# A change to a kernel

A Trainium2 kernel in raw Bass. Each change is traced through the code before it is run; then its result is given, and at the end why.

## The inputs

From the reference program:

~~~python
kernel_name = 'mk_flamingo_gated_d2_seqx_r4_91dbd7'
~~~

The reference program's inputs, by name, type and shape:

~~~text
x: float32 [2, 1024, 256]
ctx_1024: float32 [2, 77, 256]
g_xattn: float32 [2]
g_ffn: float32 [2]
L0_xattn_Wq: float32 [256, 256]
L0_xattn_bq: float32 [256]
L0_xattn_Wk: float32 [256, 256]
L0_xattn_bk: float32 [256]
L0_xattn_Wv: float32 [256, 256]
L0_xattn_bv: float32 [256]
L0_xattn_Wo: float32 [256, 256]
L0_xattn_bo: float32 [256]
L0_ffn_Wr: float32 [256, 8]
L0_ffn_br: float32 [8]
L0_ffn_W1: float32 [8, 256, 1024]
L0_ffn_b1: float32 [8, 1024]
L0_ffn_W2: float32 [8, 1024, 256]
L0_ffn_b2: float32 [8, 256]
L1_xattn_Wq: float32 [256, 256]
L1_xattn_bq: float32 [256]
L1_xattn_Wk: float32 [256, 256]
L1_xattn_bk: float32 [256]
L1_xattn_Wv: float32 [256, 256]
L1_xattn_bv: float32 [256]
L1_xattn_Wo: float32 [256, 256]
L1_xattn_bo: float32 [256]
L1_ffn_router_weight: float32 [8, 256]
L1_ffn_router_bias: float32 [8]
L1_ffn_gate_up_proj: float32 [8, 1024, 256]
L1_ffn_gate_up_proj_bias: float32 [8, 1024]
L1_ffn_down_proj: float32 [8, 256, 512]
L1_ffn_down_proj_bias: float32 [8, 256]
~~~

## The kernel

This version passes the check below. Parts that the changes do not touch are left out, as marked.

~~~python
from contextlib import ExitStack
import numpy as np
import concourse.bass as bass
from concourse import mybir
F32 = mybir.dt.float32
R32 = mybir.dt.float32r
I32 = mybir.dt.int32
U32 = mybir.dt.uint32
ALU = mybir.AluOpType
ACT = mybir.ActivationFunctionType
AX = mybir.AxisListType
P = 128
LAYERS = 2
B, SEQ, D = 2, 1024, 256
N = B * SEQ
NT = N // P
KD = D // P
H, DH, S = 16, 16, 77
HC = P // DH
SC = 512
FLAT = H * S
NCH = -(-FLAT // P)
# ... lines 23 to 25 left out
E = 8
TOPK = (2, 4)
# ... lines 28 to 30 left out
MT = tuple(N * k // P + E - 1 for k in TOPK)
IDLE = E - 1
SPARE = (E + IDLE) * P
ROW = D + E
# ... lines 35 to 38 left out
GROUPS = ((0, 4), (4, 8), (8, NCH))
def first_head(c):
    return c * P // S
def build_program(nc, a):
    with ExitStack() as ctx:
        def sb(name, shape, dt=F32):
            return ctx.enter_context(nc.sbuf_tensor(name, shape, dt))
        def sem(name):
            return ctx.enter_context(nc.semaphore(name))
# ... lines 48 to 54 left out
        ident = sb("ident", [P, P])
        tri = sb("tri", [P, P])
        ones = sb("ones", [P, P])
# ... lines 58 to 82 left out
        bo = sb("bo", [P, LAYERS, D])
        br = sb("br", [P, LAYERS, E])
# ... lines 85 to 92 left out
        xt = sb("xt", [P, 4, D])
        x2 = sb("x2", [P, 4, D + 4])
        rows = sb("rows", [P, 4, ROW])
        xn = sb("xn", [P, 2, D])
# ... lines 97 to 100 left out
        probs = sb("probs", [P, 2, NCH * P])
        probsT = sb("probsT", [P, NCH * P])
        top = sb("top", [P, H])
        rden = sb("rden", [P, H])
        ob = sb("ob", [P, D])
        oT = sb("oT", [P, D])
        xg = sb("xg", [P, 2, D])
        x2T = sb("x2T", [P, D])
        st1, mv1, rs1 = sb("st1", [P, 6]), sb("mv1", [P, 2]), sb("rs1", [P, 2])
        st2, mv2, rs2 = sb("st2", [P, 6]), sb("mv2", [P, 2]), sb("rs2", [P, 2])
        logits = sb("logits", [P, E])
# ... lines 112 to 117 left out
        mask = sb("mask", [P, 2, E])
        seen = sb("seen", [P, 2, E])
        slots = sb("slots", [P, E])
# ... lines 121 to 123 left out
        ysb = sb("ysb", [P, 2, 4, D])
# ... lines 125 to 142 left out
        sig_s = probsT[:, 0:512]
        GH = SC // 2
        hT_hi = sb("hT_hi", [P, WIDE], R32)
        hT_lo = sb("hT_lo", [P, WIDE], R32)
# ... lines 147 to 154 stand in the diff
            "p (a b) -> p a b", b=d)
        tab_f = row_of(1, 0, max(MT))
        tab = sb("tab", [1, TAB, max(MT)], I32)
# ... lines 158 to 168 left out
        ps = ctx.enter_context(nc.psum_tensor("ps", [P, 8, SC], F32))
        (params_loaded, wkv_loaded, consts_made, small_made, gates_ready, bo_scaled,
         wq_hi_done, wq_lo_done, kT_ready, kT_done, kT_hi_done, kT_lo_done, keys_done, v_ready,
         v_done, v_stored, v_flat, v_blocks_done) = [sem(n) for n in (
# ... lines 173 to 176 left out
        x_loaded = [sem(f"x_loaded{r}") for r in range(4)]
        (stats1, moments1, var1, rstd1, xn_done, xnT_ready, xT_hi_done, xT_lo_done, q_ready,
# ... lines 179 to 182 left out
         code_done, seen_done, count_ready, slots_done, slot_k_done, slot_f_done, slot_done) = [
            sem(n) for n in (
# ... lines 185 to 193 left out
        x2_stored = [sem(f"x2_stored{r}") for r in range(4)]
        scattered = [sem(f"scattered{r}") for r in range(4)]
        (total_ready, seen_zero, table_step, table_ready, zeros_stored, gates_passed) = [
            sem(n) for n in ("total_ready", "seen_zero", "table_step", "table_ready",
                             "zeros_stored", "gates_passed")]
        results_loaded = [sem(f"results_loaded{r}") for r in range(2)]
        (below_done, expw_done, rsum_done, share_done, added) = [sem(n) for n in (
            "below_done", "expw_done", "rsum_done", "share_done", "added")]
        out_stored = [sem(f"out_stored{r}") for r in range(4)]
# ... lines 203 to 209 stand in the diff
                "y_at_done", "mT_ready", "mT_hi_done", "mT_lo_done", "hid_ready", "hid_dve",
                "hid_act", "gate_done", "sig_done", "up_done", "glu_done", "glu_hid", "hT_ready",
                "hT_hi_done", "hT_lo_done", "y_ready", "y_done")]
        def need(eng, s, count):
            if isinstance(count, int) and count <= 0:
                return
            eng.wait_ge(s, count)
        def gate(eng, s, count):
            if isinstance(count, int) and count <= 0:
                return
# ... lines 220 to 239 stand in the diff
                return None
            return Tile(j, s - lag)
# ... lines 242 to 264 stand in the diff
        MBASE = [0, MT[0]]
        HBASE = [0, KH[0] // 4 * MT[0]]
# ... lines 267 to 273 left out
        SCORE_BANK, PT_BANK = 2, 5
# ... lines 275 to 281 left out
        def _(sp):
# ... lines 283 to 295 left out
            def values(l):
                whole = FLAT // P
                for b in range(B):
                    n = l * B + b
                    sp.wait_ge(v_done, n + 1)
                    sp.dma_start(flat_values[l, b].rearrange("h s d -> s h d"),
                                 vals[:, :, :]).then_inc(v_stored, 16)
                    sp.wait_ge(v_stored, 16 * (n + 1))
# ... lines 304 to 307 left out
                    sp.dma_start(flat_v[0:FLAT - whole * P, whole, :],
                                 src[whole * P:FLAT]).then_inc(v_flat, 16)
            def load_results(t, cl):
                K = TOPK[cl]
                gate(sp, added, adds(cl, t.at - 1) if cl or t.c > 1 or t.at is not t.c else 0)
                sp.dma_start(x2in[:, t.par, :], tile_of(attended[cl][bass.ds(t.at, 1)])
                             ).then_inc(results_loaded[t.par], 16)
                src = results[cl][SPARE:].rearrange("(k t p) d -> t p k d", k=K, p=P)
# ... lines 316 to 323 stand in the diff
                for e in range(E):
                    c = sp.value_load(cnt_i[0:1, e:e + 1], min_val=0, max_val=N)
                    sp.dma_start(dispatched[l][bass.ds(c + e * REGION, P), :],
# ... lines 327 to 334 stand in the diff
                    before = MBASE[l] if isinstance(t.at, int) and t.at < 4 \
                        else t.at + (MBASE[l] - 3)
                    gate(sp, mT_ready, before)
                    gate(sp, y_at_done, before)
# ... lines 339 to 342 left out
                loops = (MT[l] - 4) // 4
                with sp.Fori(0, loops) as j:
                    for u in range(4):
                        load(Tile(j, 4 + u))
                for t in range(4 + 4 * loops, MT[l]):
# ... lines 348 to 354 stand in the diff
                sp.dma_start(split_bias[part].rearrange("e n -> (e n)").rearrange(
                    "(p n) -> p n", p=P), t[:, :].bitcast(F32)).then_inc(bias_stored, 16)
            with sp.Fori(0, NT // 4 - 1) as j:
                for u in range(4):
                    t = Tile(j, 4 + u)
                    gate(sp, x2_done, t.at - 3)
                    sp.dma_start(xt[:, t.slot, :], tile_of(x_tiles[bass.ds(t.at, 1)])
                                 ).then_inc(x_loaded[t.slot], 16)
# ... lines 363 to 386 left out
            for r in range(4):
                sp.wait_ge(out_stored[r], 16 * (NT // 4))
        @block.gpsimd
        def _(pool):
# ... lines 391 to 396 left out
            def load_raw(e):
                pool.dma_start(raw[:, :], tile_of(a["weights"][bass.ds(e, 1)])
                               ).then_inc(raw_loaded, 16)
            def split(slot, e):
                pool.dma_start(w_bias[:, slot, :].bitcast(F32), split_bias[:, bass.ds(e, 1), :]
                               .rearrange("h a n -> h (a n)")).then_inc(bias_loaded, 16)
                gate(pool, raw_loaded, (e + 1) * 16)
                pool.tensor_scalar(w_hi[:, slot, :], raw[:, :], 1.0, 1.0, ALU.mult,
                                   ALU.mult).then_inc(hi_done, 1)
                gate(pool, hi_done, e + 1)
                pool.tensor_tensor(w_lo[:, slot, :], raw[:, :], w_hi[:, slot, :].bitcast(F32),
                                   ALU.subtract).then_inc(split_done, 1)
# ... lines 409 to 455 left out
            for k, s in enumerate(scattered + y_scattered):
                pool.dma_start(idle_part(k), idle_rows[:, :]).then_inc(s, HEAD_START)
            pool.wait_ge(params_loaded, 16 * 8)
            pool.tensor_scalar(b_hi[:, :], braw[:, :], 1.0, 1.0, ALU.mult,
                               ALU.mult).then_inc(bias_split, 1)
            pool.wait_ge(bias_split, 1)
            pool.tensor_tensor(b_lo[:, :], braw[:, :], b_hi[:, :].bitcast(F32),
# ... lines 463 to 491 stand in the diff
                        gate(pool, code_done, T + 1)
                        gate(pool, rows_done, T + 1)
                        for k in range(TOPK[l]):
                            pool.indirect_dma_start(
                                out=dispatched[l], out_offset=bass.IndirectOffsetOnAxis(
# ... lines 497 to 502 stand in the diff
                    if t := row_tile(l, j, s, 2):
                        G = t.at + MBASE[l]
                        gate(pool, y_at_done, G + 1)
# ... lines 506 to 514 stand in the diff
                            tab[0:1, n, bass.ds(t.at, 1)], min_val=lo, max_val=hi)
                        flags = [read(SPLIT0, 0, 1), read(SPLIT1, 0, 1)]
                        nxt = read(NEXT, 1, LAYERS * E - 1)
                        after = read(LOAD, 2, LAYERS * E - 1)
                        for slot in range(2):
                            with pool.If(flags[slot]):
                                split(slot, nxt)
                                gate(pool, split_done, nxt + 1)
# ... lines 523 to 533 stand in the diff
            pool.wait_ge(table_ready, 1)
# ... lines 535 to 541 left out
            pool.wait_ge(raw_loaded, 16 * (LAYERS * E + 1))
        @block.scalar
        def _(act):
            for r in range(4):
                act.sem_inc(x2_stored[r], HEAD_START)
            act.wait_ge(params_loaded, 16 * 8)
            act.activation(tgates[:, :], gates[:, :], ACT.Tanh).then_inc(gates_ready, 1)
            act.activation(wq_hi[:, :, :, :], wq[:, :, :, :], ACT.Copy).then_inc(wq_hi_done, 1)
# ... lines 550 to 553 left out
            def combine_weights(at, cl):
                C = at + NT * cl
                need(act, share_done, C)
                need(act, rsum_done, C)
                need(act, below_done, C + 1)
# ... lines 559 to 584 stand in the diff
                            act.activation(q_hi[:, c, :], ps[:, 1, c * P:(c + 1) * P],
# ... lines 586 to 606 stand in the diff
                        need(act, x2_done, T + 1)
                        need(act, best_kept, T + 1)
                        act.dma_start(tile_of(attended[l][bass.ds(Z.at, 1)]), x2[:, Z.slot, :]
                                      ).then_inc(x2_stored[Z.slot], 16)
                attention_steps(act, step)
            def experts(l):
                halves = KH[l] // 4
                def row_part(t):
                    need(act, hid_ready, (t.at + MBASE[l]) * 2)
                    need(act, mT_ready, t.at + MBASE[l] + 1)
                    act.activation(xT_hi[:, :], ps[:, 0, 0:D], ACT.Copy).then_inc(mT_hi_done, 1)
# ... lines 618 to 627 stand in the diff
                            need(act, hT_ready, h_t.at * halves + (HBASE[l] + h + 1))
                            act.activation(hT_hi[:, h * SC:(h + 1) * SC], ps[:, 3 + h, :],
                                           ACT.Copy).then_inc(hT_hi_done, 1)
                    if t and l == 0:
                        need(act, hT_ready, t.at * 2)
                        need(act, hid_ready, t.at * 2 + 2)
                        act.activation(hid[:, SC:WIDE], ps[:, 2, :], ACT.Relu
                                       ).then_inc(hid_act, 1)
                    if t and l == 1:
                        need(act, glu_hid, t.at * 2)
                        for h in range(2):
                            half = slice(h * GH, (h + 1) * GH)
                            need(act, gate_done, t.at * 2 + (h + 1))
                            act.activation(sig_s[:, half], gate_s[:, half], ACT.Sigmoid,
                                           scale=1.702).then_inc(sig_done, 1)
                    if n:
                        row_part(n)
# ... lines 645 to 653 left out
        def _(dve):
# ... lines 655 to 698 left out
            def combine(t, cl):
                K, C = TOPK[cl], t.at + NT * cl
# ... lines 701 to 711 left out
                for k in range(K):
                    if k:
                        dve.wait_ge(added, adds(cl, t.at) + k)
                    prev = xt[:, t.slot, :] if k else x2in[:, t.par, 0:D]
                    dve.scalar_tensor_tensor(
                        out=xt[:, t.slot, :], in0=ysb[:, t.par, k, :], scalar=share[:, k:k + 1],
                        in1=prev, op0=ALU.mult, op1=ALU.add).then_inc(added, 1)
            def attention(l):
                K = TOPK[l]
                def first_moments(A):
                    T = A.at + NT * l
                    if l == 0:
                        need(dve, x_loaded[A.slot], (A.quad + 1) * 16)
                    else:
                        combine(A, 0)
# ... lines 727 to 732 stand in the diff
                    a_cols, n_a = HPB * S, full * HPB
                    banks = ps[:, SCORE_BANK:SCORE_BANK + full, 0:a_cols].rearrange(
                        "p b (h s) -> p b h s", h=HPB)
                    last = ps[:, SCORE_BANK + full, 0:rest * S].rearrange(
                        "p (h s) -> p h s", h=rest)
                    top_a = top[:, 0:n_a].rearrange("p (b h) -> p b h", b=full)
                    need(dve, scores_ready, T + 1)
                    dve.tensor_reduce(top_a, banks, AX.X, ALU.max).then_inc(max_done, 1)
                    dve.tensor_reduce(top[:, n_a:H], last, AX.X, ALU.max).then_inc(max_done, 1)
                    need(dve, pT_ready, T * 3 - 3)
                    need(dve, max_done, T * 2 + 2)
                    dve.tensor_tensor(
                        probs[:, Q.par, 0:n_a * S].rearrange("p (b h s) -> p b h s", b=full,
                                                             h=HPB),
                        banks, over(top_a, 3, S), ALU.subtract
                    ).then_inc(shifted_part, 1)
                    dve.tensor_tensor(
                        probs[:, Q.par, n_a * S:FLAT].rearrange("p (h s) -> p h s", h=rest),
                        last, over(top[:, n_a:H], 2, S), ALU.subtract
                    ).then_inc(shifted, 1)
                def choose(R, Z):
# ... lines 754 to 765 stand in the diff
                        dve.max(best[:, :], logits[:, :]).then_inc(best_done, 1)
                        gate(dve, best_done, T + 1)
                        dve.max_index(best_at[:, :], best[:, :], logits[:, :]
# ... lines 769 to 792 left out
                    if R:
                        need(dve, chosen_done, T + 1)
                        dve.tensor_reduce(mask[:, R.par, :], chosen[:, R.slot, :, 0:K], AX.X,
                                          ALU.add).then_inc(mask_done, 1)
                        dve.tensor_tensor(
                            ranked[:, :, 0:K], chosen[:, R.slot, :, 0:K],
                            over(rank_rows[:, 0:K], 1, E),
                            ALU.mult).then_inc(ranked_done, 1)
# ... lines 801 to 805 left out
                    if R:
                        need(dve, mask_done, T + 1)
                        need(dve, seen_done, T)
                        dve.tensor_tensor(seen[:, 1 - R.par, :], seen[:, R.par, :],
                                          mask[:, R.par, :], ALU.add).then_inc(seen_done, 1)
                        need(dve, ranked_done, T + 1)
                        dve.tensor_reduce(ranks[:, :], ranked[:, :, 0:K], AX.X,
                                          ALU.add).then_inc(ranks_done, 1)
                        need(dve, ranks_done, T + 1)
                        dve.tensor_scalar(rows[:, R.slot, D:ROW], ranks[:, :],
# ... lines 816 to 822 stand in the diff
                        dve.tensor_tensor(xT_lo[:, :], ps[:, 0, 0:D], xT_hi[:, :].bitcast(F32),
# ... lines 824 to 829 stand in the diff
                            dve.scalar_tensor_tensor(
# ... lines 831 to 843 stand in the diff
                        need(dve, pv_ready, TF + 1)
                        dve.reciprocal(rden[:, :].rearrange("p (h o) -> p h o", o=1),
                                       out[:, :, DH:DV]).then_inc(rden_done, 1)
                        need(dve, oT_ready, TF)
                        need(dve, rden_done, TF + 1)
                        dve.tensor_tensor(ob[:, :].rearrange("p (h d) -> p h d", h=H),
# ... lines 850 to 859 stand in the diff
                            out=x2[:, F.slot, 0:D], in0=ps[:, 7, 0:D], scalar=tgates[:, l:l + 1],
                            in1=xg[:, F.par, :], op0=ALU.mult, op1=ALU.add
                        ).then_inc(x2_done, 1)
# ... lines 863 to 876 stand in the diff
            steps = [0]
            def table(l):
                M = MT[l]
# ... lines 880 to 930 left out
            def experts(l):
# ... lines 932 to 935 left out
                def row_part(t, place):
                    G = t.at + MBASE[l]
# ... lines 938 to 947 stand in the diff
                    place = place_of(n) if n else None
                    if h_t:
                        for h in range(halves):
                            need(dve, hT_hi_done, h_t.at * halves + (HBASE[l] + h + 1))
                            dve.tensor_tensor(
                                hT_lo[:, h * SC:(h + 1) * SC], ps[:, 3 + h, :],
                                hT_hi[:, h * SC:(h + 1) * SC].bitcast(F32), ALU.subtract
                            ).then_inc(hT_lo_done, 1)
                    if t and l == 0:
                        need(dve, hT_ready, t.at * 2)
                        need(dve, hid_ready, t.at * 2 + 1)
                        dve.tensor_scalar(hid[:, 0:SC], ps[:, 1, :], 0.0, None, ALU.max
                                          ).then_inc(hid_dve, 1)
                    if t and l == 1:
                        for h in range(2):
                            T = t.at * 2 + h
                            half = slice(h * GH, (h + 1) * GH)
                            need(dve, hid_ready, T + (MBASE[1] * 2 + 1))
                            dve.tensor_scalar(gate_s[:, half], ps[:, 1 + h, 0:GH], 7.0, None,
                                              ALU.min).then_inc(gate_done, 1)
                            dve.tensor_scalar(up_s[:, half], ps[:, 1 + h, GH:2 * GH], 7.0, -7.0,
                                              ALU.min, ALU.max).then_inc(up_done, 1)
                            need(dve, sig_done, T + 1)
                            dve.tensor_tensor(gate_s[:, half], gate_s[:, half],
                                              sig_s[:, half], ALU.mult).then_inc(glu_done, 1)
                            if h == 0:
                                need(dve, hT_ready, t.at + HBASE[1])
                            need(dve, glu_done, T + 1)
                            dve.scalar_tensor_tensor(
                                out=hid[:, half], in0=up_s[:, half], scalar=1.0,
                                in1=gate_s[:, half], op0=ALU.add, op1=ALU.mult
                            ).then_inc(glu_hid, 1)
                    if n:
                        row_part(n, place)
# ... lines 982 to 1000 left out
        def _(pe):
            def keys_values(l):
# ... lines 1003 to 1007 left out
                for b in range(B):
                    for c in range(KD):
                        n = (l * B + b) * KD + c
                        need(pe, kT_done, n - 1)
                        for k in range(KD):
                            mm = pe.matmul(ps[:, n % 2, 0:S], wkv[:, l, 0, k, c * P:(c + 1) * P],
# ... lines 1014 to 1016 left out
                    for k in range(KD):
                        mm = pe.matmul(ps[0:S, 2, 0:D], ctxT[:, b, k, :], wkv[:, l, 1, k, :],
# ... lines 1019 to 1023 left out
            def transposed(bank, src, ready):
                for c in range(KD):
                    mm = pe.transpose(ps[:, bank, c * P:(c + 1) * P],
                                      src[:, c * P:(c + 1) * P], ident[:, :])
                mm.then_inc(ready, 1)
            def split_product(out, terms, start=True, stop=True):
                for n, (l_hi, l_lo, r_hi, r_lo) in enumerate(terms):
                    for m, (lhs, rhs) in enumerate(((l_hi, r_hi), (l_hi, r_lo), (l_lo, r_hi))):
                        mm = pe.matmul(out, lhs, rhs, start=start and n == 0 and m == 0,
                                       stop=stop and n == len(terms) - 1 and m == 2)
                return mm
            def attention(l):
                def scores(Q):
                    T = Q.at + NT * l
                    batch = Q.at // (NT // B)
                    need(pe, shifted, T)
                    need(pe, q_lo_done, T * 2 + 2)
                    for c, h, n in pieces:
                        at = (h - c * HC) * S
                        keys = [key[:, bass.ds(batch, 1), c, at:at + n * S].rearrange(
                            "p a n -> p (a n)") for key in (key_hi, key_lo)]
                        mm = split_product(
# ... lines 1046 to 1070 stand in the diff
                                (wq_hi[:, l, k, c * P:(c + 1) * P],
                                 wq_lo[:, l, k, c * P:(c + 1) * P],
                                 xT_hi[:, k * P:(k + 1) * P], xT_lo[:, k * P:(k + 1) * P])
# ... lines 1074 to 1083 stand in the diff
                                    ps[:, 7, at:at + SPAN * DV], probsT[:, c * P:(c + 1) * P],
                                    v_blocks[:, bass.ds(batch, 1), c, :].rearrange(
# ... lines 1086 to 1101 stand in the diff
                                           wo[:, l, k, :], start=k == 0, stop=k == KD - 1)
# ... lines 1103 to 1119 stand in the diff
                pe.wait_ge(slots_done, NT * (l + 1))
                pe.wait_ge(seen_done, NT * (l + 1))
                pe.matmul(ps[:, 0, 0:E], ones[:, :], seen[:, 0, :], start=True,
                          stop=True).then_inc(total_ready, 1)
            def experts(l):
                def row_part(t):
                    G = t.at + MBASE[l]
                    need(pe, mT_lo_done, G)
                    pe.wait_ge(rows_loaded[t.slot], (t.quad + (uses(l, t.slot) + 1)) * 16)
# ... lines 1129 to 1133 left out
                def first_product(t, slot, expert):
                    T = t.at
                    pe.wait_ge(split_done, expert + (l * E + 1))
                    pe.wait_ge(bias_loaded, (expert + (l * E + 1)) * 16)
# ... lines 1138 to 1163 left out
                def hidden_transposes(t):
                    halves = KH[l] // 4
                    need(pe, hT_lo_done, t.at * halves + HBASE[l])
                    for h in range(halves):
                        if l == 0:
                            need(pe, (hid_dve, hid_act)[h], t.at + 1)
                        for c in range(4):
                            if l == 1 and c % 2 == 0:
                                need(pe, glu_hid, t.at * 2 + (c // 2 + 1))
                            mm = pe.transpose(ps[:, 3 + h, c * P:(c + 1) * P],
# ... lines 1174 to 1176 left out
                def step(j, s):
                    t, n, h_t, y_t = [row_tile(l, j, s, lag) for lag in (0, -1, 1, 2)]
                    slot = look_up(t, SLOT, 1) if t else None
                    expert = look_up(t, EXPERT, E - 1) if t else None
                    y_slot = look_up(y_t, SLOT, 1) if y_t else None
                    if y_t:
                        second_product(y_t, y_slot)
                    if h_t:
                        hidden_transposes(h_t)
                    if t:
                        first_product(t, slot, expert)
                    if n:
                        row_part(n)
# ... lines 1190 to 1245 left out
~~~

## The check

Each version is built for the chip and then run in the instruction-level simulator with its race detector on. The run must end, and the outputs must be finite and agree with the reference within bounds. A version can fail by a data race, a semaphore race, a deadlock, NaN or inf, wrong values, a read of memory that it has not written, or a refusal by the build. The simulator fills memory that was never written with NaN and refuses most reads of bytes that still belong to an earlier tile.

## Change 1, to the kernel above

~~~diff
--- before.py
+++ after.py
@@ -147,8 +147,8 @@
         xm = sb("xm", [P, 4, ROW])
         wq = xm[:, :, :].rearrange("p a b -> p (a b)")[:, 0:LAYERS * KD * D].rearrange(
             "p (l k n) -> p l k n", l=LAYERS, k=KD)
-        y = ysb[:, 0]
-        y_at = sb("y_at", [P, 4], U32)
+        y = ysb[:, :].rearrange("p a b c -> p (a b) c")
+        y_at = sb("y_at", [P, 8], U32)
         TAB = 8
         ROWAT, EXPERT, SLOT, SPLIT0, SPLIT1, NEXT, LOAD, PLACE = range(TAB)
         row_of = lambda n, c0, d: probs[0:1, n, c0:c0 + E * max(MT)].rearrange(
@@ -203,7 +203,7 @@
         raw_loaded, hi_done, split_done, bias_split, bias_stored, bias_loaded = [sem(n) for n in (
             "raw_loaded", "hi_done", "split_done", "bias_split", "bias_stored", "bias_loaded")]
         rows_loaded = [sem(f"rows_loaded{r}") for r in range(4)]
-        y_scattered = [sem(f"y_scattered{r}") for r in range(4)]
+        y_scattered = [sem(f"y_scattered{r}") for r in range(8)]
         (y_at_done, mT_ready, mT_hi_done, mT_lo_done, hid_ready, hid_dve, hid_act, gate_done,
          sig_done, up_done, glu_done, glu_hid, hT_ready, hT_hi_done, hT_lo_done, y_ready, y_done) = [
             sem(n) for n in (
@@ -220,20 +220,23 @@
             eng.wait_ge(s, count)
             eng.sem_inc(gates_passed, 1)
         class Tile:
-            def __init__(self, j, const):
+            def __init__(self, j, const, unroll=4):
                 self.c = const
                 self.slot = const % 4
-                self.at = const if j is None else j * 4 + const
+                self.slot8 = const % 8
                 self.par = const % 2
-                self.quad = const // 4 if j is None else j + const // 4
-                self.pair = const // 2 if j is None else j * 2 + const // 2
+                self.at, self.pair, self.quad, self.oct = [
+                    const // n if j is None else j * (unroll // n) + const // n
+                    for n in (1, 2, 4, 8)]
+        LAGS = 6
+        LOOPS = (NT - LAGS) // 4
         def attention_steps(eng, step):
-            for s in range(4):
+            for s in range(LAGS):
                 step(None, s)
-            with eng.Fori(0, NT // 4 - 1) as j:
+            with eng.Fori(0, LOOPS) as j:
                 for u in range(4):
-                    step(j, 4 + u)
-            for s in range(NT, NT + 4):
+                    step(j, LAGS + u)
+            for s in range(LAGS + 4 * LOOPS, NT + LAGS):
                 step(None, s)
         def stage(j, s, lag):
             if j is None and not 0 <= s - lag < NT:
@@ -242,23 +245,25 @@
         def expert_steps(eng, l, step):
             for s in range(3):
                 step(None, s)
-            loops = (MT[l] - 4) // 4
+            loops = (MT[l] - 4) // 8
             with eng.Fori(0, loops) as j:
-                for u in range(4):
+                for u in range(8):
                     step(j, 3 + u)
-            for s in range(4 * loops + 3, MT[l] + 2):
+            for s in range(8 * loops + 3, MT[l] + 2):
                 step(None, s)
         def row_tile(l, j, s, lag):
             if j is None and not 0 <= s - lag < MT[l]:
                 return None
-            return Tile(j, s - lag)
+            return Tile(j, s - lag, 8)
         def scatter_count(l, r, quad):
             return quad * (16 * TOPK[l]) + (l * (16 * TOPK[0] * (NT // 4)) + HEAD_START)
         def idle_part(k):
             at = E * REGION + k % IDLE * P
             return dispatched[k // IDLE][at:at + P, :]
-        def uses(l, r):
-            return sum(len(range(r, MT[x], 4)) for x in range(l))
+        def uses(l, r, ring=4):
+            return sum(len(range(r, MT[x], ring)) for x in range(l))
+        def y_count(l, t):
+            return t.oct * 16 + (uses(l, t.slot8, 8) * 16 + HEAD_START)
         def adds(cl, at):
             return at * TOPK[cl] + cl * NT * TOPK[0]
         HEAD_START = 16
@@ -316,8 +321,9 @@
                 sp.dma_start(ysb[:, t.par, 0:K, :], src[bass.ds(t.at, 1)].rearrange(
                     "a p k d -> (a p) k d")).then_inc(results_loaded[t.par], 16)
             def results_there(l):
+                for r in range(8):
+                    sp.wait_ge(y_scattered[r], 16 * uses(l + 1, r, 8) + HEAD_START)
                 for r in range(4):
-                    sp.wait_ge(y_scattered[r], 16 * uses(l + 1, r) + HEAD_START)
                     sp.wait_ge(x2_stored[r], 16 * (l + 1) * (NT // 4) + HEAD_START)
             def experts(l):
                 sp.wait_ge(table_ready, l + 1)
@@ -327,8 +333,9 @@
                                  zero_rows[:, :]).then_inc(zeros_stored, 16)
                 for r in range(4):
                     sp.wait_ge(scattered[r], scatter_count(l, r, NT // 4))
-                    sp.wait_ge(y_scattered[r], uses(l, r) * 16 + HEAD_START)
-                sp.wait_ge(zeros_stored, 16 * (LAYERS * IDLE - 8 + E * (l + 1)))
+                for r in range(8):
+                    sp.wait_ge(y_scattered[r], uses(l, r, 8) * 16 + HEAD_START)
+                sp.wait_ge(zeros_stored, 16 * (LAYERS * IDLE - 12 + E * (l + 1)))
                 def load(t):
                     at = sp.value_load(tab[0:1, ROWAT, bass.ds(t.at, 1)], min_val=0,
                                        max_val=E * REGION + (IDLE - 1) * P)
@@ -348,7 +355,7 @@
                     load(Tile(None, t))
             values(0)
             sp.wait_ge(consts_made, 1)
-            for k in range(8, LAYERS * IDLE):
+            for k in range(12, LAYERS * IDLE):
                 sp.dma_start(idle_part(k), idle_rows[:, :]).then_inc(zeros_stored, 16)
             for part, t in enumerate((b_hi, b_lo)):
                 sp.wait_ge(bias_split, part + 1)
@@ -463,29 +470,18 @@
                                ALU.subtract).then_inc(bias_split, 1)
             pool.wait_ge(bo_scaled, LAYERS)
             def attention(l):
-                def moments(A, T, mom, mv, rs, var, rstd, norm):
-                    need(pool, norm, T)
+                def normalise(out, rows_in, T, mom, mv, rs, var, rstd, norm):
                     need(pool, mom, T + 1)
                     pool.tensor_tensor(rs[:, 0:1], mv[:, 1:2], eps_col[:, :],
                                        ALU.add).then_inc(var, 1)
                     need(pool, var, T + 1)
                     pool.tensor_tensor(rs[:, 1:2], rs[:, 0:1], minus_half[:, :],
                                        ALU.pow).then_inc(rstd, 1)
+                    gate(pool, rstd, T + 1)
+                    pool.tensor_scalar(out, rows_in, mv[:, 0:1], rs[:, 1:2], ALU.subtract,
+                                       ALU.mult).then_inc(norm, 1)
                 def step(j, s):
-                    A, Q, F, _, Z = [stage(j, s, lag) for lag in range(5)]
-                    if A:
-                        moments(A, A.at + NT * l, moments1, mv1, rs1, var1, rstd1, xn_done)
-                    if Q:
-                        T = Q.at + NT * l
-                        if l == 0:
-                            need(pool, x_loaded[Q.slot], (Q.quad + 1) * 16)
-                        else:
-                            need(pool, added, adds(0, Q.at + 1))
-                        need(pool, x2_done, T - 1)
-                        pool.tensor_tensor(xg[:, Q.par, :], xt[:, Q.slot, :], bo[:, l, :],
-                                           ALU.add).then_inc(xg_done, 1)
-                    if F:
-                        moments(F, F.at + NT * l, moments2, mv2, rs2, var2, rstd2, rows_done)
+                    A, _, S2, F, _, _, Z = [stage(j, s, lag) for lag in range(LAGS + 1)]
                     if Z:
                         T = Z.at + NT * l
                         gate(pool, slot_done, T + 1)
@@ -497,6 +493,24 @@
                                     ap=slot_at[:, Z.slot, k:k + 1], axis=0),
                                 in_=rows[:, Z.slot, :], in_offset=None
                             ).then_inc(scattered[Z.slot], 16)
+                    if S2:
+                        T = S2.at + NT * l
+                        if l == 0:
+                            need(pool, x_loaded[S2.slot], (S2.quad + 1) * 16)
+                        else:
+                            need(pool, added, adds(0, S2.at + 1))
+                        need(pool, x2_done, T - 1)
+                        pool.tensor_tensor(xg[:, S2.par, :], xt[:, S2.slot, :], bo[:, l, :],
+                                           ALU.add).then_inc(xg_done, 1)
+                    if A:
+                        T = A.at + NT * l
+                        gate(pool, xnT_ready, T - 1)
+                        normalise(xn[:, A.par, :], xt[:, A.slot, :], T, moments1, mv1, rs1, var1,
+                                  rstd1, xn_done)
+                    if F:
+                        gate(pool, scattered[F.slot], scatter_count(l, F.slot, F.quad))
+                        normalise(rows[:, F.slot, 0:D], x2[:, F.slot, 0:D], F.at + NT * l,
+                                  moments2, mv2, rs2, var2, rstd2, rows_done)
                 attention_steps(pool, step)
             def experts(l):
                 def step(j, s):
@@ -506,9 +520,9 @@
                         gate(pool, y_done, G + 1)
                         pool.indirect_dma_start(
                             out=results[l], out_offset=bass.IndirectOffsetOnAxis(
-                                ap=y_at[:, t.slot:t.slot + 1], axis=0),
-                            in_=y[:, t.slot, :], in_offset=None
-                        ).then_inc(y_scattered[t.slot], 16)
+                                ap=y_at[:, t.slot8:t.slot8 + 1], axis=0),
+                            in_=y[:, t.slot8, :], in_offset=None
+                        ).then_inc(y_scattered[t.slot8], 16)
                     t = row_tile(l, j, s, 1)
                     if t and not (j is None and t.c == 0):
                         read = lambda n, lo, hi: pool.value_load(
@@ -523,11 +537,11 @@
                                 load_raw(after)
                                 pool.nop()
                 expert_steps(pool, l, step)
+            attention(0)
             pool.wait_ge(bias_stored, 32)
             split(0, 0)
             pool.wait_ge(split_done, 1)
             load_raw(1)
-            attention(0)
             split(1, 1)
             pool.wait_ge(split_done, 2)
             load_raw(2)
@@ -559,26 +573,28 @@
                 act.activation(expw[:, 0:TOPK[cl]], below[:, 0:TOPK[cl]], ACT.Exp,
                                accum_out=wsum[:, :]).then_inc(expw_done, 1)
             def attention(l):
+                def copy_probs(n, TF):
+                    c0, c1 = GROUPS[n]
+                    need(act, pT_ready, TF * 3 + (n + 1))
+                    act.activation(probsT[:, c0 * P:c1 * P],
+                                   ps[:, PT_BANK + n % 2, 0:(c1 - c0) * P],
+                                   ACT.Copy).then_inc(pT_copied, 1)
                 def step(j, s):
-                    A, Q, F, R, Z = [stage(j, s, lag) for lag in range(5)]
+                    A, Q, S2, F, R, _, Z = [stage(j, s, lag) for lag in range(LAGS + 1)]
                     if Q:
                         T = Q.at + NT * l
                         need(act, q_ready, T)
                         need(act, xnT_ready, T + 1)
                         act.activation(xT_hi[:, :], ps[:, 0, 0:D], ACT.Copy
                                        ).then_inc(xT_hi_done, 1)
+                    if F:
+                        TF = F.at + NT * l
+                        need(act, pv_ready, TF)
+                        for n in range(2):
+                            copy_probs(n, TF)
                     if A and l:
                         combine_weights(A.at, 0)
-                    if F:
-                        T = F.at + NT * l
-                        need(act, pv_ready, T)
-                        for n, (c0, c1) in enumerate(GROUPS):
-                            need(act, pT_ready, T * 3 + n + 1)
-                            act.activation(probsT[:, c0 * P:c1 * P],
-                                           ps[:, PT_BANK + n % 2, 0:(c1 - c0) * P],
-                                           ACT.Copy).then_inc(pT_copied, 1)
                     if Q:
-                        T = Q.at + NT * l
                         need(act, scores_ready, T)
                         need(act, q_ready, T + 1)
                         for c in range(KD):
@@ -586,21 +602,22 @@
                                            ACT.Identity, bias=bq[:, l, c:c + 1]
                                            ).then_inc(q_hi_done, 1)
                     if F:
-                        T = F.at + NT * l
-                        need(act, proj_ready, T)
-                        need(act, oT_ready, T + 1)
-                        act.activation(oT[:, :], ps[:, 1, 0:D], ACT.Copy).then_inc(oT_copied, 1)
+                        copy_probs(2, TF)
                     if R:
-                        T = R.at + NT * l
-                        need(act, logits_ready, T)
-                        need(act, x2T_ready, T + 1)
+                        TR = R.at + NT * l
+                        need(act, logits_ready, TR)
+                        need(act, x2T_ready, TR + 1)
                         act.activation(x2T[:, :], ps[:, 0, 0:D], ACT.Copy
                                        ).then_inc(x2T_copied, 1)
-                    if Q:
-                        T = Q.at + NT * l
+                    if F:
+                        need(act, proj_ready, TF)
+                        need(act, oT_ready, TF + 1)
+                        act.activation(oT[:, :], ps[:, 1, 0:D], ACT.Copy).then_inc(oT_copied, 1)
+                    if S2:
+                        T = S2.at + NT * l
                         need(act, shifted, T + 1)
-                        act.activation(probs[:, Q.par, 0:FLAT], probs[:, Q.par, 0:FLAT], ACT.Exp,
-                                       scale=(DH ** -0.5 if l == 0 else 1.0)
+                        act.activation(probs[:, S2.par, 0:FLAT], probs[:, S2.par, 0:FLAT],
+                                       ACT.Exp, scale=(DH ** -0.5 if l == 0 else 1.0)
                                        ).then_inc(exp_done, 1)
                     if Z:
                         T = Z.at + NT * l
@@ -618,10 +635,9 @@
                 def step(j, s):
                     t, n, h_t, y_t = [row_tile(l, j, s, lag) for lag in (0, -1, 1, 2)]
                     if y_t:
-                        need(act, y_scattered[y_t.slot],
-                             y_t.quad * 16 + (uses(l, y_t.slot) * 16 + HEAD_START))
+                        need(act, y_scattered[y_t.slot8], y_count(l, y_t))
                         need(act, y_ready, y_t.at + (MBASE[l] + 1))
-                        act.activation(y[:, y_t.slot, :], ps[:, 5, 0:D], ACT.Copy
+                        act.activation(y[:, y_t.slot8, :], ps[:, 5, 0:D], ACT.Copy
                                        ).then_inc(y_done, 1)
                     if h_t:
                         for h in range(halves):
@@ -727,6 +743,7 @@
                         need(dve, added, adds(0, A.at + 1))
                     dve.bn_stats(st1[:, :], xt[:, A.slot, :]).then_inc(stats1, 1)
                     gate(dve, stats1, T + 1)
+                    gate(dve, xn_done, T)
                     dve.bn_aggr(mv1[:, :], st1[:, :]).then_inc(moments1, 1)
                 def softmax_shift(Q):
                     T = Q.at + NT * l
@@ -754,12 +771,12 @@
                     if R:
                         T = R.at + NT * l
                         need(dve, logits_ready, T + 1)
-                        dve.tensor_tensor(logits[:, :], ps[:, 0, D:D + E], br[:, l, :],
+                        dve.tensor_tensor(logits[:, :], ps[:, 1, D:D + E], br[:, l, :],
                                           ALU.add).then_inc(logits_done, 1)
                     if Z:
                         TZ = Z.at + NT * l
                         need(dve, count_ready, TZ + 1)
-                        dve.tensor_tensor(slots[:, :], ps[:, 0, D + E:D + 2 * E],
+                        dve.tensor_tensor(slots[:, :], ps[:, 1, D + E:D + 2 * E],
                                           region_base[:, :], ALU.add).then_inc(slots_done, 1)
                     if R:
                         gate(dve, logits_done, T + 1)
@@ -816,7 +833,8 @@
                                           token_ids[:, bass.ds(R.at, 1)], None, ALU.add
                                           ).then_inc(code_done, 1)
                 def step(j, s):
-                    A, Q, F, R, Z = [stage(j, s, lag) for lag in range(5)]
+                    A, Q, S2, F, _, C, Z = [stage(j, s, lag) for lag in range(LAGS + 1)]
+                    choose(C, Z)
                     if Q:
                         T = Q.at + NT * l
                         need(dve, xT_hi_done, T + 1)
@@ -824,6 +842,8 @@
                                           ALU.subtract).then_inc(xT_lo_done, 1)
                     if A:
                         first_moments(A)
+                    if S2:
+                        softmax_shift(S2)
                     if Q:
                         need(dve, q_hi_done, T * 2 + 2)
                         for c in range(KD):
@@ -831,13 +851,6 @@
                                 out=q_lo[:, c, :], in0=ps[:, 1, c * P:(c + 1) * P],
                                 scalar=bq[:, l, c:c + 1], in1=q_hi[:, c, :].bitcast(F32),
                                 op0=ALU.add, op1=ALU.subtract).then_inc(q_lo_done, 1)
-                    if A:
-                        TA = A.at + NT * l
-                        need(dve, xnT_ready, TA - 1)
-                        need(dve, rstd1, TA + 1)
-                        dve.tensor_scalar(xn[:, A.par, :], xt[:, A.slot, :], mv1[:, 0:1],
-                                          rs1[:, 1:2], ALU.subtract, ALU.mult
-                                          ).then_inc(xn_done, 1)
                     if F:
                         TF = F.at + NT * l
                         out = ps[:, 7, 0:H * DV].rearrange("p (h d) -> p h d", h=H)
@@ -850,10 +863,8 @@
                                           out[:, :, 0:DH],
                                           over(rden[:, :], 2, DH),
                                           ALU.mult).then_inc(o_done, 1)
-                    if Q:
-                        softmax_shift(Q)
-                    if F:
-                        need(dve, x2_stored[F.slot], F.quad * 16 + (l * (NT // 4) * 16 + HEAD_START))
+                        need(dve, x2_stored[F.slot],
+                             F.quad * 16 + (l * (NT // 4) * 16 + HEAD_START))
                         need(dve, xg_done, TF + 1)
                         need(dve, proj_ready, TF + 1)
                         dve.scalar_tensor_tensor(
@@ -863,14 +874,8 @@
                         need(dve, x2_done, TF + 1)
                         dve.bn_stats(st2[:, :], x2[:, F.slot, 0:D]).then_inc(stats2, 1)
                         gate(dve, stats2, TF + 1)
+                        gate(dve, rows_done, TF)
                         dve.bn_aggr(mv2[:, :], st2[:, :]).then_inc(moments2, 1)
-                    choose(R, Z)
-                    if F:
-                        need(dve, scattered[F.slot], scatter_count(l, F.slot, F.quad))
-                        need(dve, rstd2, TF + 1)
-                        dve.tensor_scalar(rows[:, F.slot, 0:D], x2[:, F.slot, 0:D], mv2[:, 0:1],
-                                          rs2[:, 1:2], ALU.subtract, ALU.mult
-                                          ).then_inc(rows_done, 1)
                 dve.memset(seen[:, 0, :], 0.0).then_inc(seen_zero, 1)
                 dve.wait_ge(seen_zero, l + 1)
                 attention_steps(dve, step)
@@ -938,10 +943,9 @@
                     need(dve, mT_hi_done, G + 1)
                     dve.tensor_tensor(xT_lo[:, :], ps[:, 0, 0:D], xT_hi[:, :].bitcast(F32),
                                       ALU.subtract).then_inc(mT_lo_done, 1)
-                    gate(dve, y_scattered[t.slot],
-                         t.quad * 16 + (uses(l, t.slot) * 16 + HEAD_START))
+                    gate(dve, y_scattered[t.slot8], y_count(l, t))
                     gate(dve, rows_loaded[t.slot], (t.quad + (uses(l, t.slot) + 1)) * 16)
-                    dve.tensor_copy(y_at[:, t.slot:t.slot + 1],
+                    dve.tensor_copy(y_at[:, t.slot8:t.slot8 + 1],
                                     xm[:, t.slot, bass.ds(place + D, 1)]).then_inc(y_at_done, 1)
                 def step(j, s):
                     t, n, h_t = [row_tile(l, j, s, lag) for lag in (0, -1, 1)]
@@ -1046,25 +1050,28 @@
                             ps[:, SCORE_BANK + h // HPB, h % HPB * S:(h % HPB + n) * S],
                             [(q_hi[:, c, :], q_lo[:, c, :], *keys)])
                     mm.then_inc(scores_ready, 1)
+                def transpose_probs(F, n):
+                    c0, c1 = GROUPS[n]
+                    need(pe, pT_copied, (F.at + NT * l) * 3 + (1 if n == 2 else 0))
+                    for c in range(c0, c1):
+                        mm = pe.transpose(ps[:, PT_BANK + n % 2, (c - c0) * P:(c - c0 + 1) * P],
+                                          probs[:, F.par, c * P:(c + 1) * P], ident[:, :])
+                    mm.then_inc(pT_ready, 1)
                 def step(j, s):
-                    _, Q, F, R, Z = [stage(j, s, lag) for lag in range(5)]
+                    _, Q, S2, F, R, C, _ = [stage(j, s, lag) for lag in range(LAGS + 1)]
+                    if S2:
+                        scores(S2)
                     if Q:
                         T = Q.at + NT * l
-                        need(pe, best_done, T - 2)
                         need(pe, xn_done, T + 1)
                         transposed(0, xn[:, Q.par, :], xnT_ready)
                     if F:
                         TF = F.at + NT * l
                         need(pe, exp_done, TF + 1)
-                        for n, (c0, c1) in enumerate(GROUPS):
-                            need(pe, pT_copied, TF * 3 + (1 if n == 2 else 0))
-                            for c in range(c0, c1):
-                                mm = pe.transpose(
-                                    ps[:, PT_BANK + n % 2, (c - c0) * P:(c - c0 + 1) * P],
-                                    probs[:, F.par, c * P:(c + 1) * P], ident[:, :])
-                            mm.then_inc(pT_ready, 1)
+                        transpose_probs(F, 0)
+                        transpose_probs(F, 1)
                     if Q:
-                        need(pe, oT_copied, T - 1)
+                        need(pe, best_done, T - 3)
                         need(pe, xT_lo_done, T + 1)
                         for c in range(KD):
                             mm = split_product(ps[:, 1, c * P:(c + 1) * P], [
@@ -1074,10 +1081,11 @@
                                 for k in range(KD)])
                         mm.then_inc(q_ready, 1)
                     if F:
+                        transpose_probs(F, 2)
                         need(pe, x2_done, TF)
                         batch = F.at // (NT // B)
                         for n, (c0, c1) in enumerate(GROUPS):
-                            need(pe, pT_copied, TF * 3 + n + 1)
+                            need(pe, pT_copied, TF * 3 + (n + 1))
                             for c in range(c0, c1):
                                 at = first_head(c) * DV
                                 mm = pe.matmul(
@@ -1086,16 +1094,15 @@
                                         "p a n -> p (a n)"),
                                     start=c == 0, stop=c == NCH - 1, skip_group_check=True)
                         mm.then_inc(pv_ready, 1)
-                    if Q:
-                        scores(Q)
-                    if F:
-                        need(pe, o_done, TF + 1)
-                        transposed(1, ob, oT_ready)
                     if R:
                         TR = R.at + NT * l
                         need(pe, rows_done, TR + 1)
                         transposed(0, rows[:, R.slot, :], x2T_ready)
                     if F:
+                        if Q:
+                            need(pe, q_lo_done, T * 2 + 2)
+                        need(pe, o_done, TF + 1)
+                        transposed(1, ob, oT_ready)
                         need(pe, oT_copied, TF + 1)
                         for k in range(KD):
                             mm = pe.matmul(ps[:, 7, 0:D], oT[:, k * P:(k + 1) * P],
@@ -1103,17 +1110,16 @@
                         mm.then_inc(proj_ready, 1)
                     if R:
                         need(pe, x2T_copied, TR + 1)
-                    if Z:
-                        TZ = Z.at + NT * l
-                        need(pe, mask_done, TZ + 1)
-                        pe.matmul(ps[:, 0, D + E:D + 2 * E], tri[:, :], mask[:, Z.par, :],
+                    if C:
+                        TC = C.at + NT * l
+                        need(pe, mask_done, TC + 1)
+                        pe.matmul(ps[:, 1, D + E:D + 2 * E], tri[:, :], mask[:, C.par, :],
                                   start=True, stop=False)
-                        mm = pe.matmul(ps[:, 0, D + E:D + 2 * E], ones[:, :],
-                                       seen[:, Z.par, :], start=False, stop=True)
-                        mm.then_inc(count_ready, 1)
+                        pe.matmul(ps[:, 1, D + E:D + 2 * E], ones[:, :], seen[:, C.par, :],
+                                  start=False, stop=True).then_inc(count_ready, 1)
                     if R:
                         for k in range(KD):
-                            mm = pe.matmul(ps[:, 0, D:D + E], x2T[:, k * P:(k + 1) * P],
+                            mm = pe.matmul(ps[:, 1, D:D + E], x2T[:, k * P:(k + 1) * P],
                                            wr[:, l, k, :], start=k == 0, stop=k == KD - 1)
                         mm.then_inc(logits_ready, 1)
                 attention_steps(pe, step)
~~~

### Trace

1. Hunks in order.
 - `y` becomes all eight [P, D] rows of `ysb`, and `y_at` gets 8 columns.
 - `y_scattered` gets 8 semaphores.
 - `Tile` gains `unroll`, `slot8` and `oct`. Attention gets `LAGS = 6`, `LOOPS = 2`.
 - Expert loops unroll by 8; `uses` takes a ring; `y_count` is new.
 - SP: results and idle-row waits go to 8 semaphores, and `zeros_stored` uses 12.
 - Pool: `normalise` writes `xn` and `rows`; the order is Z, S2, A, F; `attention(0)` comes before `split(0, 0)`.
 - ACT: `copy_probs` is split, and exp moves to S2.
 - DVE: `choose(C, Z)` comes first, both normalisations leave, and logits and slots are read from bank 1.
 - PE: scores at S2, count at C, logits and count into bank 1.

2. Loop coverage. Attention: s = 0..5, then 6..13 (two trips of 4), then 14..21. Lags are A0 Q1 S2=2 F3 R4 C5 Z6. In the loop the constants run from 0 (Z at s=6) to 9, and the largest `at` is 4+9 = 13. Z reaches 15 at s=21. Four-step trips keep `slot` and `par`. Experts: MT = 39 and 71. Layer 0 has loops = 4, steps 3..34, tail 35..40; lag −1 peaks at 24+11 = 35. Layer 1 has loops = 8, tail 67..72, peak 67. With unroll 8, `quad` = 2j + const//4 and `oct` = j + const//8, both correct. In unroll 4, `oct` has factor 0 but no attention line uses it. `t.at is not t.c` still compares equal small ints as one object.

3. Head starts. The Pool loop over `scattered + y_scattered` now covers k = 0..11, and SP stores 12 and 13. `16 * (14 - 12 + 8*(l+1))` counts two idle stores plus eight zero stores. It agrees.

4. Is a `y` slot rewritten under a scatter? For tile t in layer 0, ACT waits for `t.oct*16 + 16`: tile 8 waits 32, the head start plus tile 0. For layer 1, slot 7 was used by tiles 7, 15, 23, 31, so `uses` gives 4; slots 0 to 6 give 5. DVE gates `y_at` with the same count. The next scatter needs `y_done` and `y_at_done`, so no later increment can meet an earlier wait. A DMA is done only at its full 16, as the Trainium skill says on semaphore increments, and every wait asks for full sums.

5. Rows 4 to 7 alias `ysb[:, 1]`, the odd results tile. `results_there` waits all eight semaphores before loading. In layer 1 ACT writes after `y_ready`, far behind the last combine. Any further alias of `ysb` would be in left-out lines.

6. Bank 1 is now crowded: q, oT, logits, count. At step s PE writes q for Q = s−1 after `best_done >= T-3` = s−4, which covers tile s−5. DVE's `choose(C=s-5, Z=s-6)` reads logits, then slots, then issues `max`, which increments `best_done`. VectorE is strict FIFO per the Trainium skill, so both bank reads precede it. At s=5 the wait is 1, tile 0's best; at s=16 it is 12, tile 11 = C.

7. Remaining writers of bank 1. The oT transpose waits `q_lo_done` when Q exists, then `o_done`. At s=17 and 18 there is no Q, but `o_done` comes from DVE after that step's `choose`. Count waits `mask_done` of C, behind the logits and slots reads; at s=19 and 20 this alone protects the bank, and it does. At s=4 there is no C and nothing pending. In steps 1 to 3, Q without F, the next step's scores wait for `q_lo_done`. Before count and logits PE waits `oT_copied`.

8. Accumulation bits. Count's two matmuls are adjacent, and so are the logits' pair and each q group. A start clears bits over the bank, not data, and since each group's matmuls are adjacent, no open group in bank 1 loses its partial sum.

9. Bank 0: xn transposes, read by ACT then DVE; x2T is written after PE waited `xT_lo_done`, and the next xn transpose follows `x2T_copied`. Banks 5 and 6: group 2 reuses bank 5 after `pT_copied >= 3TF+1`. Bank 7: pv waits the previous `x2_done`, proj waits `o_done`. Scores wait `shifted >= T`.

10. Does count read `seen` too early, now that C shares the step with `mask`? `seen[C.par]` was written by `choose(C-1)`, one step earlier on DVE's FIFO queue, before the mask whose `mask_done` PE awaits. For the overwrite, `choose(C)` writes `seen[1-par]`, last read for C−1, and it has waited `count_ready` for Z = C−1. `mask` two tiles back is covered likewise.

11. Removed DVE wait on `scattered`. Pool now gates it before writing `rows[0:D]`. DVE's code columns and `slot_at` for that slot come after `logits_ready`, which follows PE's `rows_done`, which follows the gate. Tile t+4's F is at step t+7, tile t's scatter at t+6, so the gate is reachable.

12. Pool `normalise`. `mv1`: DVE gates `xn_done >= T` before `bn_aggr`. `rs1`: the removed `need(norm, T)` is replaced through `mom >= T+1`, which DVE raises only after that gate. `rs[:, 1:2]` is read after `gate(rstd, T+1)`. `xn` par is reused after `xnT_ready >= T-1`. `xt` is loaded before `stats1`, hence before `mom`. `x2` stays until tile t+4, after `x2_stored` and `rows_done`. The operands are SBUF fp32, legal for GpSimd.

13. Deadlock, one middle step s. PE scores need last step's q_lo. Pool's xn came last step. ACT copies xT_hi, DVE xT_lo, PE transposes groups 0 and 1 from last step's exp, ACT copies them, then `combine_weights`, which DVE's combine awaits. PE makes q; ACT q_hi waits `scores_ready >= T`, issued first; DVE shifts, then q_lo. PE group 2 needs one copy; ACT copies it after q_hi. PE pv, then x2T from last step's rows; DVE ob; PE oT, proj; DVE x2; Pool rows. ACT copies x2T before oT, matching PE. No cycle. xg needs `x2_done >= T-1`, tile s−4, last step. The xt load for tile t needs x2 of t−4, step t−1.

14. Probs ring: `pT_ready >= 3T-3` covers tile T−2, transposed last step. `attention(0)` before `split`: nothing in the printed attention waits `split_done`, and `bias_stored` comes from SP independently.

15. End of attention: PE waits `slots_done` and `seen_done` before the total matmul, so bank 1 is free for the expert products. Names `TF`, `T` and `TC` are set before use in each step.

16. No fault was found. The riskiest new access is q's write to bank 1 beside DVE's logits and slots reads, closed by `need(pe, best_done, T - 3)`. The remaining doubt is in left-out lines of `choose` and aliases of `ysb`. The forecast is a pass.

Verdict before the run: it passes the check (chance of passing: 84 in 100).

### Result

The version failed with a semaphore race.

~~~text
SemaphoreRace: PE (I-11983) waits for semaphore $202 bias_loaded >= 16, which can be met by Pool (I-1669) (incremented it to 16) and also by Pool (I-1678) (incremented it to 32): on hardware the wait may pass after either.
~~~

## Trying a fix

PE's wait is `pe.wait_ge(bias_loaded, (expert + (l * E + 1)) * 16)` for expert 0 of layer 0. Pool's I-1669 is the bias load of `split(0, 0)`, which takes the count to 16, and I-1678 is that of `split(1, 1)`, which takes it to 32. The moved `attention(0)` used to stand between them, with scatters whose completions Pool awaited through DVE. Now only `split_done` is awaited there, and that speaks for the raw weights. The second load is ordered neither after PE's wait nor after the first load's increments. A repair must wait for load e before issuing load e + 1. Step 14 looked only for `split_done` and `bias_stored`. The wait belongs at the head of `split`, so that every call, including any in left-out lines, is covered while the new order stays.

~~~diff
--- before.py
+++ after.py
@@ -406,4 +406,5 @@
                                ).then_inc(raw_loaded, 16)
             def split(slot, e):
+                gate(pool, bias_loaded, e * 16)
                 pool.dma_start(w_bias[:, slot, :].bitcast(F32), split_bias[:, bass.ds(e, 1), :]
                                .rearrange("h a n -> h (a n)")).then_inc(bias_loaded, 16)
~~~

Before load e exactly e loads have been issued, so `e * 16` is reachable and exact, and the next increments follow all those counted. For e = 0 `gate` returns at once. For a register e the form matches the existing `(e + 1) * 16`. The wait adds no cycle, since a bias load depends on nothing after its issue. The risk is a second fault from the reordered attention or the eight-row `y` that this race hid. Chance of passing: 77 in 100.

The patched version passed the check.

The run confirms the patch, though not on a chip: the new gate cures the race and keeps the moved `attention(0)`. It gives up any overlap of one bias load with the next. A single wait before `split(1, 1)` would likely also do, but was not run. "Now only `split_done` is awaited there" is false: `split(0, 0)` also gates `raw_loaded` and `hi_done`. That `e * 16` is exact at every call rests partly on left-out lines. "A repair must wait for load e before issuing load e + 1" is too strict: issuing the second load only after PE's wait has passed, or giving each weight slot its own semaphore, could also remove the race; neither was run.

## Why change 1 failed

The deciding rule is the message's, and the Trainium skill's DMA page agrees: with two DMAs in flight on one semaphore, early completions of the second can fill the first's count. Before the change the scatters of `attention(0)` were issued after the first bias load, and Pool followed DVE's wait on `scattered` through `rows_done`. Queue order alone does not order two writes, but a DMA's semaphore increment lands only after the earlier writes of its engine; that likely ordered the pair. A chip could therefore read unfinished `w_bias`; not run.

The trace in hindsight. Step 14 went wrong. It visited the moved block and asked only whether the move could deadlock, not what the block had separated. Reading `split(0, 0)`, `load_raw(1)`, `split(1, 1)` in sequence shows two `bias_loaded` increments with no wait on `bias_loaded` in Pool between them, and the `raw_loaded` gate of the second call standing after its issue. All of it is in printed lines.

Step 4's "every wait asks for full sums" is false comfort. A full sum proves one DMA done only if the next DMA on that semaphore cannot contribute before that one has landed, which is the warning on the page that step cites. It was argued for `y_scattered` and never applied to `bias_loaded`.

Step 16 then ranked bank 1 as the main risk and put the remaining doubt in left-out lines; the patched version passed with bank 1 as the change left it. Step 7 has a slip of its own: F is tile s−3, so step 3 already has F = 0, and only steps 1 and 2 have Q without F; the failure does not turn on it. The tile, slot and zero-store counts of steps 2 to 4 recount correctly.

To carry over. When a change moves a block out from between two DMAs that increment one semaphore, check that the second's increments are still ordered after the wait that does not count them, or after the first's full count. A wait that the issuer makes only after issuing the second does not give that order.
